# A change to a kernel

A Trainium2 kernel in raw Bass. Each change is traced through the code before it is run; then its result is given, and at the end why.

## The inputs

From the reference program:

~~~python
kernel_name = 'mk_recurrent_d1_jaxref_r8_af526f'
_drawn_inputs = setup_inputs
def setup_inputs(seed: int=0):
    np.random.seed(seed)
    _w = jnp.asarray
    def _L0_attn_setup():
        import jax, jax.numpy as jnp
        import numpy as np
        B_SZ, T, D_MODEL, N_STATE = (4, 512, 128, 32)
        D_FF = (int(8 / 3 * D_MODEL) + 7) // 8 * 8
        EPS = 1e-06
        def _rmsnorm(x, w):
            rms = jnp.sqrt(jnp.mean(x * x, axis=-1, keepdims=True) + EPS)
            return x / rms * w
        key = jax.random.key(seed)
        ks = jax.random.split(key, 8)
        return {'x': jax.random.normal(ks[0], (B_SZ, T, D_MODEL), dtype=jnp.float32), 'log_lambda': jax.random.normal(ks[1], (N_STATE,), dtype=jnp.float32) * 0.5 + 3.0, 'B_w': jax.random.normal(ks[2], (N_STATE, D_MODEL), dtype=jnp.float32) / np.sqrt(D_MODEL), 'C_w': jax.random.normal(ks[3], (D_MODEL, N_STATE), dtype=jnp.float32) / np.sqrt(N_STATE), 'D_skip': jnp.zeros((D_MODEL,), dtype=jnp.float32), 'ssm_norm_w': jnp.ones((D_MODEL,), dtype=jnp.float32), 'ffn_norm_w': jnp.ones((D_MODEL,), dtype=jnp.float32), 'w1': jax.random.normal(ks[4], (D_FF, D_MODEL), dtype=jnp.float32) / np.sqrt(D_MODEL), 'w2': jax.random.normal(ks[5], (D_MODEL, D_FF), dtype=jnp.float32) / np.sqrt(D_FF), 'w3': jax.random.normal(ks[6], (D_FF, D_MODEL), dtype=jnp.float32) / np.sqrt(D_MODEL)}
    _L0_attn_in = _L0_attn_setup()
    def _L0_ffn_setup():
        import jax, jax.numpy as jnp
        import numpy as np
        E = 8
        D = 128
        H = 256
        TOP_K = 2
        key = jax.random.key(seed)
        k_x, k_g, k_w1, k_w2 = jax.random.split(key, 4)
        B, S = (4, 256)
        inp = {'input': jax.random.normal(k_x, (B, S, D), dtype=jnp.float32), 'Wg': jax.random.normal(k_g, (D, E), dtype=jnp.float32) * 0.02, 'W1': jax.random.normal(k_w1, (E, D, H), dtype=jnp.float32) * 0.02, 'b1': jnp.zeros((E, H), dtype=jnp.float32), 'W2': jax.random.normal(k_w2, (E, H, D), dtype=jnp.float32) * 0.02, 'b2': jnp.zeros((E, D), dtype=jnp.float32)}
        return inp
    _L0_ffn_in = _L0_ffn_setup()
    _d = {'L0_attn_x': _L0_attn_in['x'], 'L0_attn_log_lambda': _L0_attn_in['log_lambda'], 'L0_attn_B_w': _L0_attn_in['B_w'], 'L0_attn_C_w': _L0_attn_in['C_w'], 'L0_attn_D_skip': _L0_attn_in['D_skip'], 'L0_attn_ssm_norm_w': _L0_attn_in['ssm_norm_w'], 'L0_attn_ffn_norm_w': _L0_attn_in['ffn_norm_w'], 'L0_attn_w1': _L0_attn_in['w1'], 'L0_attn_w2': _L0_attn_in['w2'], 'L0_attn_w3': _L0_attn_in['w3'], 'L0_ffn_Wg': _L0_ffn_in['Wg'], 'L0_ffn_W1': _L0_ffn_in['W1'], 'L0_ffn_b1': _L0_ffn_in['b1'], 'L0_ffn_W2': _L0_ffn_in['W2'], 'L0_ffn_b2': _L0_ffn_in['b2']}
    _x0 = _d['L0_attn_x']
    _d['L0_attn_x'] = jax.random.normal(jax.random.fold_in(jax.random.key(seed), 1), (16, 512, 128), dtype=_x0.dtype)
    del _x0
    return _d
def setup_inputs(seed=0):
    import zlib
    import numpy as np
    out = dict(_drawn_inputs(seed))
    spreads = {'L0_attn_D_skip': (0.0, 0.8),
     'L0_attn_ssm_norm_w': (1.0, 0.6),
     'L0_attn_ffn_norm_w': (1.0, 0.6),
     'L0_ffn_b1': (0.0, 0.313),
     'L0_ffn_b2': (0.0, 0.1)}
    factors = {}
    for name, (base, spread) in spreads.items():
        noise = np.random.default_rng([zlib.crc32(name.encode()), seed]).standard_normal(out[name].shape)
        drawn = base * np.exp(spread * noise) if base else spread * noise
        out[name] = jnp.asarray(drawn.astype(out[name].dtype))
    for name, factor in factors.items():
        out[name] = (out[name] * factor).astype(out[name].dtype)
    return out
~~~

## The kernel

This version passes the check below. Parts that the changes do not touch are left out, as marked.

~~~python
from contextlib import ExitStack
import concourse.bass as bass
from concourse import mybir
P = 128
D = 128
B = 16
T = 512
TT = T // P
TILES = B * TT
QUADS = B // 4
QT = 4 * TT
NS = 32
FF = 344
FC = (FF + P - 1) // P
E = 8
H = 256
HC = H // P
PAIRS = E * (E - 1) // 2
SLOT_TILES = (B * T + PAIRS * (P - 1)) // P
LN_EPS = 1e-5
RMS_EPS = 1e-6
OUTSIDE = B * T
X0, S0, U0, C0 = 0, D, 2 * D, 3 * D
S_LO, S_HI, C_LO, C_HI, TOKEN = C0, C0 + 1, C0 + 2, C0 + 3, C0 + 4
ROW = C0 + 5
# ... lines 26 to 34 stand in the diff
U32 = mybir.dt.uint32
I32 = mybir.dt.int32
# ... lines 37 to 39 left out
def chunk_rows(f):
    return min(P, FF - f * P)
# ... lines 42 to 48 stand in the diff
        def psum(name, shape):
            return ctx.enter_context(nc.psum_tensor(name, shape, F32))
        def sem(name):
            return ctx.enter_context(nc.semaphore(name))
        slots = nc.dram_tensor("slots", [SLOT_TILES * P, ROW], F32)
        rows = sb("rows", [P, TILES, ROW])
# ... lines 55 to 59 left out
        w2T = sb("w2T", [P, FC, D])
# ... lines 61 to 67 left out
        ones, ones_r = sb("ones", [P, P]), sb("ones_r", [P, P], F32R)
        warm = sb("warm", [P, 1])
        minus_half = sb("minus_half", [P, QT])
        pair_code, entry_no = sb("pair_code", [P, PAIRS]), sb("entry_no", [P, QUADS * PAIRS])
# ... lines 72 to 76 left out
        gap_square, var = sb("gap_square", [P, QT]), sb("var", [P, QT])
        minus_mean, var_eps, var_rms = sb("minus_mean", [P, TILES]), sb("var_eps", [P, TILES]), sb("var_rms", [P, TILES])
# ... lines 79 to 86 stand in the diff
        top, top_i = sb("top", [P, QT, 8]), sb("top_i", [P, QT, 8], U32)
        e1, e2, gap, gap_q = sb("e1", [P, QT]), sb("e2", [P, QT]), sb("gap", [P, QT]), sb("gap_q", [P, TILES])
# ... lines 89 to 94 left out
        carry, pages_now = sb("carry", [P, QUADS + 1, PAIRS]), sb("pages_now", [P, QUADS + 1, PAIRS])
# ... lines 96 to 104 left out
        square_of, msq, rz = sb("square_of", [P, TILES]), sb("msq", [P, TILES]), sb("rz", [P, TILES])
        z = [sb(f"z{i}", [P, TT, D]) for i in range(2)]
        squares = sb("squares", [P, TT, D])
        z_hi = [sb(f"z_hi{i}", [P, T], F32R) for i in range(2)]
        z_lo = [sb(f"z_lo{i}", [P, T], F32R) for i in range(2)]
        gate = [sb(f"gate{i}", [P, T]) for i in range(GATES)]
        w1_raw = gate[0][:, 0:FC * D].rearrange("p (c d) -> p c d", d=D)
        w3_raw = gate[1][:, 0:FC * D].rearrange("p (c d) -> p c d", d=D)
        w2_raw = gate[2][:, 0:FF]
        below_raw = gate[0][:, FC * D:T]
        D_row, ssm_row, Bw_raw, Cw_raw = z[1][:, 0], z[1][:, 1], z[1][0:NS, 2], z[1][:, 3]
        pair_code_i, pair_hi_i = (gate[3][:, i * PAIRS:(i + 1) * PAIRS].bitcast(I32) for i in range(2))
# ... lines 117 to 134 stand in the diff
            return rows[:, RING + t % RING, 2 * D:3 * D]
        def part_of(t):
            return rows[:, 2 * RING + t % RING, 0:D]
        def moe_of(t):
            return rows[:, 2 * RING + t % RING, D:2 * D]
        def silu_of(t):
            return rows[:, 2 * RING + t % RING, 2 * D:3 * D]
        def gated_of(t):
            return part_of(t)
        turn = psum("turn", [P, T])
        inp = psum("inp", [P, T])
        state = psum("state", [P, T])
        ffn = psum("ffn", [P, T])
        hid = [psum(f"hid{i}", [P, T]) for i in range(4)]
        wide, wide_T, moe, columns = hid[0:2], hid[2:4], [state, ffn], [turn, inp]
        x_loaded = [sem(f"x{g}_loaded") for g in range(B)]
        small_loaded, in_loaded, ffn_loaded = sem("small_loaded"), sem("in_loaded"), sem("ffn_loaded")
        W1_loaded, b1_loaded, W2_loaded = [sem(f"W1_loaded{k}") for k in range(2)], sem("b1_loaded"), sem("W2_loaded")
        b2_loaded = sem("b2_loaded")
        pad_made, pad_written, scattered = sem("pad_made"), sem("pad_written"), sem("scattered")
        pool_step, ident_made, pool_consts, dve_consts = sem("pool_step"), sem("ident_made"), sem("pool_consts"), sem("dve_consts")
        masks_made, tables_made, tokens_made = sem("masks_made"), sem("tables_made"), sem("tokens_made")
        bw_t, cw_t, in_w_made, C_hi_done, C_lo_done = sem("bw_t"), sem("cw_t"), sem("in_w_made"), sem("C_hi_done"), sem("C_lo_done")
        lam_tanh_done, lam_done, Dw_made = sem("lam_tanh_done"), sem("lam_done"), sem("Dw_made")
        ffn_w_t, ffn_hi, ffn_lo, w2T_done = sem("ffn_w_t"), sem("ffn_hi"), sem("ffn_lo"), sem("w2T_done")
        W1_shifted, W1_hi_done, W1_lo_done = sem("W1_shifted"), sem("W1_hi_done"), sem("W1_lo_done")
        stats_done, ln_step, var_done = sem("stats_done"), sem("ln_step"), sem("var_done")
        a_done, rstd_done, shift_done, q_step, q_done = sem("a_done"), sem("rstd_done"), sem("shift_done"), sem("q_step"), sem("q_done")
        u_act, u_dve, u_t, u_T_done = sem("u_act"), sem("u_dve"), sem("u_t"), sem("u_T_done")
        in_mm, in_copied, topped, routed = sem("in_mm"), sem("in_copied"), sem("topped"), sem("routed")
        route_step, gap_done, tanh_done, sign_done, hot_done = sem("route_step"), sem("gap_done"), sem("tanh_done"), sem("sign_done"), sem("hot_done")
        row_ends_done = sem("row_ends_done")
        bu_t, hs_done, hs_hi_done, hs_lo_done = sem("bu_t"), sem("hs_done"), sem("hs_hi_done"), sem("hs_lo_done")
# ... lines 168 to 176 stand in the diff
        slots_loaded = [sem(f"slots_loaded{i}") for i in range(RING)]
        stored = [sem(f"stored{i}") for i in range(RING)]
        x_t, x_hi_done, x_lo_done = sem("x_t"), sem("x_hi_done"), sem("x_lo_done")
        wide_mm, relu_act, relu_dve, wide_t, h_T_done = sem("wide_mm"), sem("relu_act"), sem("relu_dve"), sem("wide_t"), sem("h_T_done")
        moe_mm, part_done, moe_done, silu_done, gated_done, out_done = sem("moe_mm"), sem("part_done"), sem("moe_done"), sem("silu_done"), sem("gated_done"), sem("out_done")
        def tiles_of(quad):
            return slice(quad * QT, (quad + 1) * QT)
        def tile(g, j):
            return g * TT + j
        def turns(g):
            return turn if g < 4 and g % 2 == 0 else state
        def inps(g):
            return hid[0] if g < 4 and g % 2 == 1 else inp
        def states(k, j):
            return turn if k == 0 and j % 2 == 1 else state
        def z_ready(eng, g):
            if g < POOL_ZS:
# ... lines 194 to 201 stand in the diff
        @block.sync
        def _(sp):
            def load_x(g):
                sp.dma_start(rows[:, g * TT:(g + 1) * TT, X0:X0 + D],
                             x_v[g:g + 1].rearrange("o p j d -> p (o j) d")).then_inc(x_loaded[g], 16)
            def load_W1(k):
                of = slice(k * E // 2, (k + 1) * E // 2)
                sp.dma_start(W1_stage[:, of], W1[of].rearrange("e d h -> d e h")).then_inc(W1_loaded[k], 16)
                sp.dma_start(W1_row0[:, of], W1[of, 0:1, :].rearrange("e d h -> d e h")
                             .to_broadcast([P, E // 2, H])).then_inc(W1_loaded[k], 16)
# ... lines 212 to 214 left out
            for w, raw in ((w1, w1_raw), (w3, w3_raw)):
                sp.dma_start(raw[:, 0:FF // P, :], w[0:full, :].rearrange("(c p) d -> p c d", p=P)).then_inc(ffn_loaded, 16)
                sp.dma_start(raw[0:FF - full, FC - 1, :], w[full:FF, :]).then_inc(ffn_loaded, 16)
            sp.dma_start(w2_raw, w2).then_inc(ffn_loaded, 16)
# ... lines 219 to 226 left out
            sp.wait_ge(pad_made, 2)
            for n in range(0, SLOT_TILES, 13):
                sp.dma_start(slots.ap()[n * P:(n + 13) * P, :].rearrange("(n p) c -> p n c", p=P),
                             pad_row[:].unsqueeze(1).to_broadcast([P, 13, ROW])).then_inc(pad_written, 16)
            sp.wait_ge(W1_shifted, 2)
            sp.dma_start(W1_stage[0:1], b1.rearrange("(o e) h -> o e h", o=1)).then_inc(b1_loaded, 16)
            sp.dma_start(b2_all, b2.rearrange("(o e) d -> o e d", o=1).to_broadcast([P, E, D])).then_inc(b2_loaded, 16)
            sp.wait_ge(scattered, TILES * 16)
            for t in range(SLOT_TILES):
# ... lines 236 to 251 stand in the diff
            nc.gpsimd.memset(ones[:], 1.0).then_inc(pool_step, 1)
            pool.wait_ge(pool_step, 1)
            nc.gpsimd.affine_select(out=ident[:], in_=ident[:], compare_op=ALU.not_equal, fill=1.0, base=0,
                                    pattern=[[-1, P]], channel_multiplier=1).then_inc(ident_made, 1)
            nc.gpsimd.affine_select(out=below_raw, in_=ones[:], compare_op=ALU.is_gt, fill=0.0, base=0,
# ... lines 257 to 259 left out
            nc.gpsimd.iota(rows[:, :, TOKEN:TOKEN + 1].rearrange("p t o -> p (t o)").bitcast(I32), pattern=[[P, TILES]],
# ... lines 261 to 266 left out
            at = 0
# ... lines 268 to 274 left out
            def a_pow(k):
                of = tiles_of(k)
                pool.wait_ge(pool_step, 2)
                pool.wait_ge(var_done, k + 1)
                nc.gpsimd.tensor_tensor(a_all[:, of], var_rms[:, of], minus_half[:], ALU.pow).then_inc(a_done, 1)
                pool.wait_ge(a_done, k + 1)
                nc.gpsimd.tensor_tensor(shift[:, of], minus_mean[:, of], a_all[:, of], ALU.mult).then_inc(shift_done, 1)
            def rstd_pow(k):
                of = tiles_of(k)
                pool.wait_ge(var_done, k + 1)
                nc.gpsimd.tensor_tensor(rstd[:, of], var_eps[:, of], minus_half[:], ALU.pow).then_inc(rstd_done, 1)
            def norm_scales(k):
                of = tiles_of(k)
                pool.wait_ge(rstd_done, k + 1)
                nc.gpsimd.tensor_tensor(t1[:], var_eps[:, of], rstd[:, of], ALU.mult)
                nc.gpsimd.tensor_tensor(t2[:], var_rms[:, of], a_all[:, of], ALU.mult).then_inc(q_step, 1)
                pool.wait_ge(q_step, k + 1)
                nc.gpsimd.tensor_tensor(rrms[:, of], a_all[:, of], t1[:], ALU.mult)
                nc.gpsimd.tensor_tensor(q[:, of], rstd[:, of], t2[:], ALU.mult).then_inc(q_done, 1)
# ... lines 294 to 304 left out
            def row_ends(k):
# ... lines 306 to 311 left out
                nc.gpsimd.tensor_scalar(rows[:, of, S_HI], lean[:], -0.5, 0.5, ALU.mult, ALU.add).then_inc(lean_step, 1)
# ... lines 313 to 317 left out
                nc.gpsimd.tensor_copy(rows[:, of, U0], rrms[:, of]).then_inc(row_ends_done, 1)
            def z_scale_factor(first, groups, done):
                of = slice(first * TT, (first + groups) * TT)
                pool.wait_ge(squared, first + groups)
                nc.gpsimd.tensor_scalar(msq[:, of], square_of[:, of], 1.0 / D, RMS_EPS, ALU.mult, ALU.add).then_inc(msq_done, 1)
                pool.wait_ge(msq_done, done + 1)
                nc.gpsimd.tensor_tensor(rz[:, of], msq[:, of], minus_half[:, 0:groups * TT], ALU.pow).then_inc(rz_done, 1)
            def z_scale(g):
                of = slice(g * TT, (g + 1) * TT)
                pool.wait_ge(rz_done, g + 1)
                if g == 1:
                    pool.wait_ge(Dw_made, 1)
# ... lines 330 to 336 stand in the diff
                    pool.wait_ge(pad_written, 16 * 7)
# ... lines 338 to 349 stand in the diff
            rstd_pow(0)
            norm_scales(0)
            for g in range(4):
                v_tiles(g)
            a_pow(1)
            rstd_pow(1)
            norm_scales(1)
            row_ends(0)
# ... lines 358 to 364 stand in the diff
                if even:
                    for g in range(4 * quad, 4 * quad + 2):
                        v_tiles(g)
# ... lines 368 to 393 stand in the diff
            def store(t):
                pool.wait_ge(out_done, t + 1)
                nc.gpsimd.indirect_dma_start(
                    out_rows, bass.IndirectOffsetOnAxis(ap=row_of(t)[:, TOKEN:TOKEN + 1].bitcast(U32), axis=0),
                    out_of(t), None, bounds_check=B * T - 1, oob_is_err=False).then_inc(stored[t % RING], 16)
            for t in range(SLOT_TILES):
# ... lines 400 to 402 left out
            store(SLOT_TILES - 1)
            for i in range(RING):
                pool.wait_ge(stored[i], 16 * len(range(i, SLOT_TILES, RING)))
        @block.scalar
        def _(act):
# ... lines 408 to 410 left out
            act.dma_start(D_row, D_skip.rearrange("(o d) -> o d", o=1).to_broadcast([P, D])).then_inc(small_loaded, 16)
            act.dma_start(ssm_row, ssm_norm_w.rearrange("(o d) -> o d", o=1).to_broadcast([P, D])).then_inc(small_loaded, 16)
            act.dma_start(ffn_col[:], ffn_norm_w.rearrange("(d o) -> d o", o=1)).then_inc(small_loaded, 16)
            act.dma_start(Cw_raw.rearrange("d (b n) -> d b n", n=NS), C_w.unsqueeze(1).to_broadcast([D, 4, NS])).then_inc(small_loaded, 16)
# ... lines 415 to 433 left out
            def in_copy(g):
# ... lines 435 to 438 left out
                sums = inps(g)[:, 0:TT * IN_W].rearrange("p (j c) -> p j c", c=IN_W)
                nc.scalar.activation(bu_tok[:, :, g % 4, :], sums[:, :, 0:NS], ACT.Copy)
                nc.scalar.activation(logits[:, g % 4 * TT:(g % 4 + 1) * TT, :], sums[:, :, NS:IN_W], ACT.Copy).then_inc(in_copied, 1)
            def gap_to_tanh(k):
                act.wait_ge(gap_done, k + 1)
                nc.scalar.activation(gap_tanh[:, tiles_of(k)], gap_q[:, tiles_of(k)], ACT.Tanh, scale=0.5).then_inc(tanh_done, 1)
            def hs_high(k):
# ... lines 446 to 448 left out
                nc.scalar.activation(hs_hi[:], hs[:], ACT.Copy).then_inc(hs_hi_done, 1)
            def square(g):
                if g:
                    x1_ready(act, g)
                    act.wait_ge(squared, g)
                for j in range(TT):
# ... lines 455 to 461 stand in the diff
                if g >= 2:
                    act.wait_ge(hid_mm, 2 * FC * (g - 1))
                nc.scalar.activation(z_hi[g % 2][:], turn[:], ACT.Copy).then_inc(z_hi_done, 1)
            def silu(n):
                k = chunk_rows(n % FC)
                act.wait_ge(hid_mm, 2 * n + 1)
                if n >= GATES:
                    act.wait_ge(ffn_mm, n // FC - 1)
                nc.scalar.activation(gate[n % GATES][0:k, :], hid[n % 2 * 2][0:k, :], ACT.Silu).then_inc(gate_done, 1)
            def W1_high(k):
                of = slice(k * E // 2, (k + 1) * E // 2)
                act.wait_ge(b1_loaded, 16)
                nc.scalar.activation(W1_both[:, of, 0:H], W1_stage[:, of], ACT.Copy).then_inc(W1_hi_done, 1)
            act.wait_ge(small_loaded, 16 * 8)
            act.wait_ge(ffn_w_t, 1)
            for i in range(2):
                nc.scalar.activation(w13T_hi[i][:], hid[2 + i][:, 0:FF], ACT.Copy, scale=ffn_col[:, 0:1]).then_inc(ffn_hi, 1)
# ... lines 479 to 497 left out
            for c in range(FC):
                n = chunk_rows(c)
                made = nc.scalar.activation(w2T[0:n, c, :], ffn[0:n, c * D:(c + 1) * D], ACT.Copy)
# ... lines 501 to 507 left out
            u_tiles(5)
# ... lines 509 to 521 stand in the diff
                silu(3 * i)
                silu(3 * i + 1)
                if odd:
                    hs_high(quad)
                if even:
# ... lines 527 to 529 left out
                if i >= 1 and i + 1 < B:
# ... lines 531 to 550 left out
                if even:
# ... lines 552 to 554 left out
                if odd and quad + 1 < QUADS:
# ... lines 556 to 559 left out
                    square(8)
# ... lines 561 to 573 stand in the diff
                    act.wait_ge(wide_mm, t - 1)
                nc.scalar.activation(xT_hi[t % 2], columns[t % 2][:, 0:P], ACT.Copy).then_inc(x_hi_done, 1)
            def relu(t):
# ... lines 577 to 579 left out
                nc.scalar.activation(h[t % 2][:, 0:H], wide[t % 2][:, 0:H], ACT.Relu,
                                     scale=row_of(t)[:, C_LO:C_LO + 1]).then_inc(relu_act, 1)
            def h_T_copy(t):
# ... lines 583 to 585 left out
                nc.scalar.activation(h_T[t % 2][:], wide_T[t % 2][:], ACT.Copy).then_inc(h_T_done, 1)
# ... lines 587 to 592 left out
            for t in range(SLOT_TILES + 2):
                if t + 2 < SLOT_TILES:
# ... lines 595 to 597 left out
                if t + 1 < SLOT_TILES:
# ... lines 599 to 606 stand in the diff
            nc.vector.memset(C_lo[:].bitcast(F32), 0.0)
# ... lines 608 to 611 left out
            for at in (last_end, free, from_row):
                made = nc.vector.memset(at[:], 0.0)
# ... lines 614 to 619 left out
            def norm_factors(k):
                of = tiles_of(k)
                sums = [bn[:, of, i] for i in range(6)]
# ... lines 623 to 625 left out
                nc.vector.tensor_tensor(square_sum[:], sums[2], sums[5], ALU.add).then_inc(ln_step, 1)
# ... lines 627 to 644 left out
            def route(g):
                dve.wait_ge(in_copied, g + 1)
                if g % 4 == 0 and g:
                    dve.wait_ge(route_step, 3 * (g // 4) - 1)
                for j in range(TT):
                    made = nc.vector.max(top[:, g % 4 * TT + j, :], logits[:, g % 4 * TT + j, :])
                made.then_inc(topped, 1)
                dve.wait_ge(topped, g + 1)
                for j in range(TT):
                    made = nc.vector.max_index(top_i[:, g % 4 * TT + j, :], top[:, g % 4 * TT + j, :], logits[:, g % 4 * TT + j, :])
                made.then_inc(routed, 1)
            def route_gap(k):
                dve.wait_ge(routed, 4 * k + 4)
                nc.vector.tensor_copy(e1[:], top_i[:, :, 0])
                nc.vector.tensor_copy(e2[:], top_i[:, :, 1])
                nc.vector.tensor_tensor(gap[:], top[:, :, 0], top[:, :, 1], ALU.subtract).then_inc(route_step, 1)
                dve.wait_ge(route_step, 3 * k + 1)
                dve.wait_ge(q_done, k + 1)
                nc.vector.tensor_tensor(gap_q[:, tiles_of(k)], gap[:], q[:, tiles_of(k)], ALU.mult).then_inc(gap_done, 1)
                nc.vector.tensor_tensor(first_low[:], e1[:], e2[:], ALU.is_lt)
                nc.vector.tensor_tensor(e_low[:], e1[:], e2[:], ALU.min)
                nc.vector.tensor_tensor(e_high[:], e1[:], e2[:], ALU.max).then_inc(route_step, 1)
            def route_hot(k):
                dve.wait_ge(route_step, 3 * k + 2)
                dve.wait_ge(tables_made, 3)
                nc.vector.scalar_tensor_tensor(code[:, tiles_of(k)], e_low[:], float(E), e_high[:], ALU.mult, ALU.add).then_inc(route_step, 1)
                nc.vector.tensor_scalar(sign[:, tiles_of(k)], first_low[:], 2.0, -1.0, ALU.mult, ALU.add).then_inc(sign_done, 1)
                dve.wait_ge(route_step, 3 * k + 3)
                if k:
                    dve.wait_ge(rank_mm, k)
                nc.vector.tensor_tensor(one_hot[:, 0:QT, :], code[:, tiles_of(k)].unsqueeze(2).to_broadcast([P, QT, PAIRS]),
                                        pair_code[:].unsqueeze(1).to_broadcast([P, QT, PAIRS]), ALU.is_equal).then_inc(hot_done, 1)
# ... lines 677 to 701 left out
            def places(k):
# ... lines 703 to 711 left out
                nc.vector.tensor_reduce(place[:, tiles_of(k)], row_in, AX.X, ALU.add).then_inc(page_step, 1)
                dve.wait_ge(page_step, step + 10)
                nc.vector.tensor_copy(place_i[:, tiles_of(k)], place[:, tiles_of(k)]).then_inc(placed, 1)
            def next_pages(k):
                step = STEPS * k
                dve.wait_ge(page_step, step + 10)
                nc.vector.scalar_tensor_tensor(moved[:], page_counts[:, k, 1:PAIRS + 1], 0.0, page_ends[:, k, 1:PAIRS + 1],
                                               ALU.is_gt, ALU.mult).then_inc(page_step, 1)
                nc.vector.tensor_copy(page_counts[:, k + 1, 0:1], page_ends[:, k, PAIRS:PAIRS + 1])
                nc.vector.scalar_tensor_tensor(free[:], pages_now[:, k + 1, :], float(P), carry[:, k + 1, :], ALU.mult, ALU.subtract)
                dve.wait_ge(page_step, step + 11)
                nc.vector.tensor_tensor(last_end[:], last_end[:], moved[:], ALU.max).then_inc(page_step, 1)
                dve.wait_ge(page_step, step + 12)
                nc.vector.scalar_tensor_tensor(from_row[:], last_end[:], float(P), free[:], ALU.mult, ALU.subtract).then_inc(page_step, 1)
            def scan(k):
                dve.wait_ge(bu_t, k + 1)
                dve.wait_ge(lam_done, 1)
                nc.vector.tensor_tensor_scan(hs[:], lam[:, 0:1].to_broadcast([P, T]), state[:], 0.0, ALU.mult,
                                             ALU.add).then_inc(hs_done, 1)
            def hs_low(k):
# ... lines 732 to 754 stand in the diff
                nc.vector.tensor_tensor(z_lo[g % 2][:], turn[:], z_hi[g % 2][:].bitcast(F32), ALU.subtract).then_inc(z_lo_done, 1)
            def gate_value(n):
                k = chunk_rows(n % FC)
                dve.wait_ge(gate_done, n + 1)
                dve.wait_ge(hid_mm, 2 * n + 2)
# ... lines 760 to 788 stand in the diff
                nc.vector.tensor_tensor(W1_stage[:, of], W1_stage[:, of], W1_row0[:, of], ALU.subtract).then_inc(W1_shifted, 1)
            def W1_low(k):
                of = slice(k * E // 2, (k + 1) * E // 2)
# ... lines 792 to 794 left out
            def tile_table_of_pairs():
                entries = "p q c -> p (q c)"
                dve.wait_ge(page_step, STEPS * (QUADS - 1) + 10)
                nc.vector.tensor_scalar(passed_ends, page_ends[:, :, 1:PAIRS + 1], tile_no[:, 0:1], None, ALU.is_le).then_inc(table_step, 1)
                dve.wait_ge(table_step, 1)
                nc.vector.tensor_reduce(pair_of[:], passed_ends.rearrange(entries), AX.X, ALU.add).then_inc(table_step, 1)
# ... lines 801 to 855 left out
            route_hot(0)
# ... lines 857 to 863 left out
            stats(13)
# ... lines 865 to 876 stand in the diff
                    residual(quad - 1, 3)
                if i == 0:
# ... lines 879 to 909 stand in the diff
                    rank_rows(quad)
                    residual(quad, 2)
# ... lines 912 to 919 stand in the diff
                    tile_table_of_pairs()
                if i == 8:
                    expert_numbers()
                if 9 <= i < 11:
# ... lines 924 to 932 stand in the diff
                                        ALU.subtract).then_inc(x_lo_done, 1)
# ... lines 934 to 937 left out
            def combine(t, of):
                bias = [b2_all[:, bass.ds(of[k], 1), :].rearrange("p o d -> p (o d)") for k in range(2)]
                dve.wait_ge(moe_mm, t + 1)
                nc.vector.scalar_tensor_tensor(part_of(t), bias[0], row_of(t)[:, S_LO:S_LO + 1], moe[t % 2][:, 0:D],
                                               ALU.mult, ALU.add).then_inc(part_done, 1)
                dve.wait_ge(part_done, t + 1)
                nc.vector.scalar_tensor_tensor(moe_of(t), bias[1], row_of(t)[:, S_HI:S_HI + 1], part_of(t),
                                               ALU.mult, ALU.add).then_inc(moe_done, 1)
            def add_x(t):
                dve.wait_ge(gated_done, t + 1)
                nc.vector.tensor_tensor(out_of(t), gated_of(t), row_of(t)[:, X0:X0 + D], ALU.add).then_inc(out_done, 1)
# ... lines 949 to 954 left out
            for t in range(SLOT_TILES + 4):
# ... lines 956 to 962 left out
                if 2 <= t < SLOT_TILES + 2:
# ... lines 964 to 966 left out
                if t + 2 < SLOT_TILES:
# ... lines 968 to 979 stand in the diff
                pe.matmul(out_ap, w_hi, v_hi, start=True, stop=False)
                pe.matmul(out_ap, w_hi, v_lo, start=False, stop=False)
                return pe.matmul(out_ap, w_lo, v_hi, start=False, stop=True)
            def u_transpose(g):
                if g == 2 or g == 3:
                    pe.wait_ge(u_T_done, g - 1)
                if g >= 4:
                    pe.wait_ge(u_T_done, g)
                    pe.wait_ge(x1_done, g // 4 * TT)
# ... lines 989 to 993 left out
            def in_product(g):
# ... lines 995 to 999 left out
                for j in range(TT):
                    at = j * IN_W
# ... lines 1002 to 1028 left out
            def z_transpose(g):
                if g:
                    pe.wait_ge(z_lo_done, g)
                else:
                    pe.wait_ge(x1_done, TT)
# ... lines 1034 to 1037 left out
            def hidden(g, f):
# ... lines 1039 to 1044 left out
                for i in range(2):
                    cols = slice(f * P, f * P + k)
                    three(hid[n % 2 * 2 + i][0:k, :], w13T_hi[i][:, cols], w13T_lo[i][:, cols], z_hi[g % 2][:],
                          z_lo[g % 2][:]).then_inc(hid_mm, 1)
            def ffn_product(g, tiles):
                if 0 in tiles:
                    pe.wait_ge(gv_done, (g + 1) * FC)
# ... lines 1052 to 1066 stand in the diff
            pe.transpose(hid[0][:, 0:NS], Bw_raw, ident[0:NS, 0:NS]).then_inc(bw_t, 1)
            pe.wait_ge(ffn_loaded, 16 * 5)
# ... lines 1069 to 1073 left out
            for c in range(FC):
                k = chunk_rows(c)
                made = pe.transpose(ffn[0:k, c * D:(c + 1) * D], w2_raw[:, c * P:c * P + k], ident[:])
# ... lines 1077 to 1092 left out
            pe.wait_ge(w2T_done, 1)
            for j in range(TT):
# ... lines 1095 to 1101 stand in the diff
                last = i % 2 == 0 and 2 <= i <= 2 * (QUADS - 1)
                hidden(i, 0)
                if last:
                    state_output(quad - 1, 3)
                if odd:
                    bu_transpose(quad)
                hidden(i, 1)
                if even:
# ... lines 1110 to 1123 stand in the diff
                    in_product(4 * quad + 1)
                if odd:
                    state_output(quad, 0)
                hidden(i, 2)
                if even:
                    u_transpose(4 * quad + 3)
                    in_product(4 * quad + 2)
                    in_product(4 * quad + 3)
                if odd:
                    state_output(quad, 1)
                    rank_products(quad, i - 1)
                    state_output(quad, 2)
                if i == 7:
# ... lines 1137 to 1145 stand in the diff
                    pe.wait_ge(x_lo_done, t - 1)
                pe.transpose(columns[t % 2][:, 0:P], row_of(t)[:, U0:U0 + D], ident[:]).then_inc(x_t, 1)
            def first_product(t, of):
# ... lines 1149 to 1151 left out
                for k in range(2):
                    at = wide[t % 2][:, k * H:(k + 1) * H]
# ... lines 1154 to 1182 left out
            for t in range(-1, SLOT_TILES + 1):
# ... lines 1184 to 1190 left out
                if t >= 0 and t + 2 < SLOT_TILES:
                    x_transpose(t + 2)
                if t + 1 < SLOT_TILES:
                    first_product(t + 1, of[t + 1])
                if 0 <= t < SLOT_TILES:
# ... lines 1196 to 1204 stand in the diff
_OUTS = [((B, T, D), 'float32')]
# ... lines 1206 to 1223 left out
~~~

## The check

Each version is built for the chip and then run in the instruction-level simulator with its race detector on. The run must end, and the outputs must be finite and agree with the reference within bounds. A version can fail by a data race, a semaphore race, a deadlock, NaN or inf, wrong values, a read of memory that it has not written, or a refusal by the build. The simulator fills memory that was never written with NaN and refuses most reads of bytes that still belong to an earlier tile.

## Change 1, to the kernel above

~~~diff
--- before.py
+++ after.py
@@ -26,9 +26,7 @@
 IN_W = NS + E
 RING = 16
 GATES = 2 * FC
-POOL_ZS = 4
-DELAYED = 1
-EARLY = B - DELAYED
+POOL_ZS = 8
 STEPS = 13
 F32 = mybir.dt.float32
 F32R = mybir.dt.float32r
@@ -42,7 +40,6 @@
 def build(nc, x, log_lambda, B_w, C_w, D_skip, ssm_norm_w, ffn_norm_w, w1, w2, w3, Wg, W1, b1, W2, b2, out):
     x_v = x.rearrange("b (j p) d -> b p j d", p=P)
     out_rows = out.rearrange("b t d -> (b t) d")
-    out_v = out.rearrange("b (j p) d -> b p j d", p=P)
     with ExitStack() as ctx:
         def sb(name, shape, dt=F32):
             return ctx.enter_context(nc.sbuf_tensor(name, shape, dt))
@@ -79,8 +76,7 @@
         a_all, rstd = sb("a_all", [P, TILES]), sb("rstd", [P, TILES])
         t1, t2 = sb("t1", [P, QT]), sb("t2", [P, QT])
         shift, q, rrms = sb("shift", [P, TILES]), sb("q", [P, TILES]), sb("rrms", [P, TILES])
-        u_T_both = sb("u_T", [P, 2, T])
-        u_T = [u_T_both[:, i] for i in range(2)]
+        u_T = [sb(f"u_T{i}", [P, T]) for i in range(2)]
         bu_tok, logits = sb("bu_tok", [P, TT, 4, NS]), sb("logits", [P, QT, E])
         hs = sb("hs", [P, T])
         hs_hi, hs_lo = sb("hs_hi", [P, T], F32R), sb("hs_lo", [P, T], F32R)
@@ -117,18 +113,8 @@
         entry_no_i = gate[3][:, 2 * PAIRS:(2 + QUADS) * PAIRS].bitcast(I32)
         h, h_T = gate[0:2], gate[2:4]
         b2_all = W1_row0[:, 0:E * D // H].rearrange("p a (b d) -> p (a b) d", d=D)
-        xT_hi = [hs_hi[:, i * P:(i + 1) * P] for i in range(2)]
-        xT_lo = [hs_lo[:, i * P:(i + 1) * P] for i in range(2)]
-        def x1_of(g):
-            if g >= EARLY:
-                return u_T_both[:, g - EARLY].rearrange("p (j d) -> p j d", d=D)
-            return rows[:, g * TT:(g + 1) * TT, S0:S0 + D]
-        def x_again(g):
-            return rows[:, g * TT:(g + 1) * TT, X0:X0 + D]
-        def g_again(g):
-            return rows[:, g * TT:(g + 1) * TT, U0:U0 + D]
-        def out_again(g):
-            return rows[:, g * TT:(g + 1) * TT, S0:S0 + D]
+        xT_hi = [z_hi[i][:, 0:P] for i in range(2)]
+        xT_lo = [z_lo[i][:, 0:P] for i in range(2)]
         def row_of(t):
             return rows[:, t % RING, :]
         def out_of(t):
@@ -168,9 +154,7 @@
         rank_mm, rank_read, lean_step = sem("rank_mm"), sem("rank_read"), sem("lean_step")
         v_factor, v_done, c_mm, x1_done = sem("v_factor"), sem("v_done"), sem("c_mm"), sem("x1_done")
         table_step, tile_table, tile_table_t, experts_done = sem("table_step"), sem("tile_table"), sem("tile_table_t"), sem("experts_done")
-        page_step, placed, emptied = sem("page_step"), sem("placed"), sem("emptied")
-        x_back, g_back, base_step = [sem(f"x{g}_back") for g in range(EARLY, B)], [sem(f"g{g}_back") for g in range(EARLY, B)], sem("base_step")
-        base_made, finished, out_written = sem("base_made"), sem("finished"), sem("out_written")
+        page_step, placed = sem("page_step"), sem("placed")
         squared, msq_done, rz_done, z_pool, z_dve = sem("squared"), sem("msq_done"), sem("rz_done"), sem("z_pool"), sem("z_dve")
         z_t, z_hi_done, z_lo_done = sem("z_t"), sem("z_hi_done"), sem("z_lo_done")
         hid_mm, gate_done, gv_done, ffn_mm, s_done = sem("hid_mm"), sem("gate_done"), sem("gv_done"), sem("ffn_mm"), sem("s_done")
@@ -194,8 +178,8 @@
                 eng.wait_ge(z_pool, g + 1)
             else:
                 eng.wait_ge(z_dve, g - POOL_ZS + 1)
-        SCATTERS = {2: (0,), 3: (1, 2), 5: (3, 4), 6: (5,), 7: (15, 6), 8: (7,), 9: (8,), 10: (9,), 11: (10,), 12: (11,),
-                    13: (12,), 14: (13,), 15: (14,)}
+        SCATTERS = {2: (0,), 3: (1, 2), 5: (3, 4), 6: (5,), 7: (6,), 8: (7,), 9: (8,), 10: (9,), 11: (10,), 12: (11,), 13: (12,),
+                    14: (13,), 15: (14,)}
         def x1_ready(eng, g):
             eng.wait_ge(x1_done, (g // 4 + 1) * TT)
         block = ctx.enter_context(nc.Block())
@@ -236,16 +220,6 @@
                 if t >= RING:
                     sp.wait_ge(stored[t % RING], 16 * (t // RING))
                 sp.dma_start(row_of(t), slots.ap()[t * P:(t + 1) * P, :]).then_inc(slots_loaded[t % RING], 16)
-            for g in range(EARLY, B):
-                sp.dma_start(x_again(g), x_v[g:g + 1].rearrange("o p j d -> p (o j) d")).then_inc(x_back[g - EARLY], 16)
-            for i in range(RING):
-                sp.wait_ge(stored[i], 16 * len(range(i, SLOT_TILES, RING)))
-            for g in range(EARLY, B):
-                sp.dma_start(g_again(g), out_v[g:g + 1].rearrange("o p j d -> p (o j) d")).then_inc(g_back[g - EARLY], 16)
-            for g in range(EARLY, B):
-                sp.wait_ge(finished, g - EARLY + 1)
-                sp.dma_start(out_v[g:g + 1].rearrange("o p j d -> p (o j) d"), out_again(g)).then_inc(out_written, 16)
-            sp.wait_ge(out_written, 16 * DELAYED)
         @block.gpsimd
         def _(pool):
             nc.gpsimd.memset(ident[:], 0.0)
@@ -330,7 +304,7 @@
                     pool.wait_ge(cw_t, 1)
                 if g >= 2:
                     pool.wait_ge(z_t, g - 1)
-                nc.gpsimd.tensor_tensor(z[g % 2][:], x1_of(g), rz[:, of].unsqueeze(2).to_broadcast([P, TT, D]),
+                nc.gpsimd.tensor_tensor(z[g % 2][:], rows[:, of, S0:S0 + D], rz[:, of].unsqueeze(2).to_broadcast([P, TT, D]),
                                         ALU.mult).then_inc(z_pool, 1)
             def scatter(g):
                 if g == 0:
@@ -338,12 +312,12 @@
                     pool.wait_ge(tokens_made, 1)
                 pool.wait_ge(placed, g // 4 + 1)
                 pool.wait_ge(row_ends_done, g // 4 + 1)
-                if g < EARLY:
-                    pool.wait_ge(s_done, g + 1)
-                else:
-                    pool.wait_ge(emptied, 2)
                 for j in range(TT):
                     t = tile(g, j)
+                    if j == 0:
+                        pool.wait_ge(s_done, g + 1)
+                    elif g == B - 1 and j == TT // 2:
+                        pool.wait_ge(s_done, g + 2)
                     nc.gpsimd.indirect_dma_start(slots.ap(), bass.IndirectOffsetOnAxis(ap=place_i[:, t:t + 1], axis=0),
                                                  rows[:, t, :], None).then_inc(scattered, 16)
             a_pow(0)
@@ -358,7 +332,7 @@
             for g in range(2):
                 z_scale_factor(g, 1, g)
                 z_scale(g)
-            for i in range(EARLY):
+            for i in range(B):
                 quad = i // 2 + 1
                 even = i % 2 == 0 and quad < QUADS
                 odd = i % 2 == 1 and quad < QUADS
@@ -368,26 +342,25 @@
                 if i + 2 < POOL_ZS:
                     z_scale_factor(i + 2, 1, i + 2)
                     z_scale(i + 2)
-                if POOL_ZS <= i + 2 < 8:
-                    z_scale_factor(i + 2, 1, i + 2)
                 if even:
                     for g in range(4 * quad + 2, 4 * quad + 4):
                         v_tiles(g)
+                if i == 0:
+                    rstd_pow(2)
+                    norm_scales(2)
+                    a_pow(3)
+                if i == 1:
+                    rstd_pow(3)
+                    norm_scales(3)
                 if i == 6:
-                    z_scale_factor(8, 4, 8)
+                    z_scale_factor(8, 4, POOL_ZS)
                 if i == 9:
-                    z_scale_factor(12, 4, 9)
-                if even and quad + 1 < QUADS:
-                    a_pow(quad + 1)
-                if odd and quad + 1 < QUADS:
-                    rstd_pow(quad + 1)
-                    norm_scales(quad + 1)
+                    z_scale_factor(12, 4, POOL_ZS + 1)
                 if odd:
                     row_ends(quad)
                 for g in SCATTERS.get(i, ()):
                     scatter(g)
-            for g in SCATTERS[EARLY]:
-                scatter(g)
+            scatter(B - 1)
             def gated(t):
                 pool.wait_ge(silu_done, t + 1)
                 nc.gpsimd.tensor_tensor(gated_of(t), row_of(t)[:, S0:S0 + D], silu_of(t), ALU.mult).then_inc(gated_done, 1)
@@ -455,7 +428,7 @@
                     t = tile(g, j)
                     if g == 0:
                         act.wait_ge(x1_done, j + 1)
-                    made = nc.scalar.activation(squares[:, j, :], x1_of(g)[:, j, :], ACT.Square, accum_out=square_of[:, t:t + 1])
+                    made = nc.scalar.activation(squares[:, j, :], rows[:, t, S0:S0 + D], ACT.Square, accum_out=square_of[:, t:t + 1])
                 made.then_inc(squared, 1)
             def z_high(g):
                 act.wait_ge(z_t, g + 1)
@@ -509,13 +482,7 @@
             z_high(1)
             u_tiles(6)
             u_tiles(7)
-            def empty_rows():
-                x1_ready(act, B - 1)
-                delayed = slice(EARLY * TT, B * TT)
-                fill = ones[:].unsqueeze(1).to_broadcast([P, DELAYED * TT, D])
-                nc.scalar.activation(rows[:, delayed, S0:S0 + D], fill, ACT.Copy).then_inc(emptied, 1)
-                nc.scalar.activation(rows[:, delayed, X0:X0 + D], fill, ACT.Copy, scale=0.0).then_inc(emptied, 1)
-            def ffn_steps(i):
+            for i in range(B):
                 quad = i // 2 + 1
                 even = i % 2 == 0 and quad < QUADS
                 odd = i % 2 == 1 and quad < QUADS
@@ -561,13 +528,9 @@
                 if i == 5:
                     for g in range(9, 12):
                         square(g)
-                if i == 6:
-                    empty_rows()
                 if 7 <= i < 9:
                     square(2 * i - 2)
                     square(2 * i - 1)
-            for i in range(EARLY):
-                ffn_steps(i)
             def x_high(t):
                 act.wait_ge(x_t, t + 1)
                 if t >= 2:
@@ -599,8 +562,6 @@
                     relu(t + 1)
                 if t < SLOT_TILES:
                     h_T_copy(t)
-            for i in range(EARLY, B):
-                ffn_steps(i)
         @block.vector
         def _(dve):
             nc.vector.memset(C_hi[:].bitcast(F32), 0.0)
@@ -732,23 +693,16 @@
                 dve.wait_ge(hs_hi_done, k + 1)
                 nc.vector.tensor_tensor(hs_lo[:], hs[:], hs_hi[:].bitcast(F32), ALU.subtract).then_inc(hs_lo_done, 1)
             def residual(k, j):
-                def some(first, n):
-                    return rows[:].rearrange("p (g j) c -> p g j c", j=TT)[:, first:first + n, j, S0:S0 + D]
+                at = rows[:].rearrange("p (g j) c -> p g j c", j=TT)[:, 4 * k:4 * k + 4, j, S0:S0 + D]
                 if j == 0:
                     dve.wait_ge(v_done, 4 * k + 4)
                 dve.wait_ge(c_mm, 4 * k + j + 1)
-                sums = states(k, j)[:].rearrange("p (g d) -> p g d", d=D)
-                if k < QUADS - 1:
-                    nc.vector.tensor_tensor(some(4 * k, 4), sums, some(4 * k, 4), ALU.add).then_inc(x1_done, 1)
-                else:
-                    kept = u_T_both[:].rearrange("p g (j d) -> p g j d", d=D)[:, 0:DELAYED, j, :]
-                    nc.vector.tensor_tensor(some(4 * k, 4 - DELAYED), sums[:, 0:4 - DELAYED], some(4 * k, 4 - DELAYED), ALU.add)
-                    nc.vector.tensor_tensor(kept, sums[:, 4 - DELAYED:4], some(EARLY, DELAYED), ALU.add).then_inc(x1_done, 1)
+                nc.vector.tensor_tensor(at, states(k, j)[:].rearrange("p (g d) -> p g d", d=D), at, ALU.add).then_inc(x1_done, 1)
             def z_scale(g):
                 of = slice(g * TT, (g + 1) * TT)
-                dve.wait_ge(rz_done, g + 1 if g < 8 else 9 if g < 12 else 10)
+                dve.wait_ge(rz_done, POOL_ZS + (1 if g < 12 else 2))
                 dve.wait_ge(z_t, g - 1)
-                nc.vector.tensor_tensor(z[g % 2][:], x1_of(g), rz[:, of].unsqueeze(2).to_broadcast([P, TT, D]),
+                nc.vector.tensor_tensor(z[g % 2][:], rows[:, of, S0:S0 + D], rz[:, of].unsqueeze(2).to_broadcast([P, TT, D]),
                                         ALU.mult).then_inc(z_dve, 1)
             def z_low(g):
                 dve.wait_ge(z_hi_done, g + 1)
@@ -760,29 +714,14 @@
                 nc.vector.tensor_tensor(gate[n % GATES][0:k, :], hid[n % 2 * 2 + 1][0:k, :], gate[n % GATES][0:k, :],
                                         ALU.mult).then_inc(gv_done, 1)
             def second_residual(g):
-                at = x1_of(g)
+                at = rows[:, g * TT:(g + 1) * TT, S0:S0 + D]
                 dve.wait_ge(ffn_mm, g + 1)
                 nc.vector.tensor_tensor(at, ffn[:].rearrange("p (j d) -> p j d", d=D), at, ALU.add).then_inc(s_done, 1)
-            def gate_again(g):
-                k = g - EARLY
-                dve.wait_ge(g_back[k], 16)
-                dve.wait_ge(x_back[k], 16)
-                dve.wait_ge(s_done, g + 1)
-                nc.vector.tensor_tensor(out_again(g), x1_of(g), g_again(g), ALU.mult).then_inc(base_step, 1)
-                dve.wait_ge(base_step, k + 1)
-                nc.vector.tensor_tensor(out_again(g), out_again(g), x_again(g), ALU.add).then_inc(finished, 1)
-            def base_of_last(g):
-                dve.wait_ge(g_back[g - EARLY], 16)
-                dve.wait_ge(x_back[g - EARLY], 16)
-                nc.vector.tensor_tensor(x1_of(g), x1_of(g), g_again(g), ALU.mult).then_inc(base_step, 1)
-                dve.wait_ge(base_step, DELAYED)
-                nc.vector.tensor_tensor(x1_of(g), x1_of(g), x_again(g), ALU.add).then_inc(base_made, 1)
-            def finish_last(g):
-                dve.wait_ge(ffn_mm, g + 1)
-                nc.vector.tensor_tensor(out_again(g), ffn[:].rearrange("p (j d) -> p j d", d=D), g_again(g), ALU.mult).then_inc(s_done, 1)
-                dve.wait_ge(base_made, 1)
-                dve.wait_ge(s_done, B)
-                nc.vector.tensor_tensor(out_again(g), out_again(g), x1_of(g), ALU.add).then_inc(finished, 1)
+            def second_residual_of_half(g, k):
+                half = slice(k * TT // 2, (k + 1) * TT // 2)
+                at = rows[:, g * TT:(g + 1) * TT, S0:S0 + D][:, half]
+                dve.wait_ge(ffn_mm, g + 1 + k)
+                nc.vector.tensor_tensor(at, (state, ffn)[k][:].rearrange("p (j d) -> p j d", d=D)[:, half], at, ALU.add).then_inc(s_done, 1)
             def W1_shift(k):
                 of = slice(k * E // 2, (k + 1) * E // 2)
                 dve.wait_ge(W1_loaded[k], 32)
@@ -865,12 +804,13 @@
             z_low(1)
             stats(14)
             stats(15)
-            def ffn_steps(i):
+            for i in range(B):
                 quad = i // 2 + 1
                 even = i % 2 == 0 and quad < QUADS
                 odd = i % 2 == 1 and quad < QUADS
                 last = i % 2 == 0 and 2 <= i <= 2 * (QUADS - 1)
                 if odd:
+                    route_hot(quad)
                     scan(quad)
                 gate_value(3 * i)
                 if last:
@@ -879,31 +819,30 @@
                     rank_rows(0)
                     page_counting(0)
                 gate_value(3 * i + 1)
+                if odd:
+                    hs_low(quad)
                 if last:
                     places(quad - 1)
                     if quad < QUADS:
                         next_pages(quad - 1)
-                if odd:
-                    hs_low(quad)
                 if even:
                     route(4 * quad)
                 if i >= 1 and i + 1 < B:
                     z_low(i + 1)
                 if odd:
                     residual(quad, 0)
-                    route_gap(quad)
-                if i and i != EARLY:
+                if i:
                     second_residual(i - 1)
-                if odd:
-                    route_hot(quad)
-                if even:
-                    route(4 * quad + 1)
                 if i == 0:
                     places(0)
                     next_pages(0)
+                if even:
+                    route(4 * quad + 1)
                 if odd:
                     residual(quad, 1)
                 gate_value(3 * i + 2)
+                if i >= POOL_ZS - 2 and i + 2 < B:
+                    z_scale(i + 2)
                 if even:
                     route(4 * quad + 2)
                 if odd:
@@ -912,8 +851,7 @@
                     page_counting(quad)
                 if even:
                     route(4 * quad + 3)
-                if i >= POOL_ZS - 2 and i + 2 < B:
-                    z_scale(i + 2)
+                    route_gap(quad)
                 if i == 0:
                     norm_factors(3)
                 if i == 6:
@@ -924,9 +862,8 @@
                     W1_shift(i - 9)
                 if 12 <= i < 14:
                     W1_low(i - 12)
-            for i in range(EARLY):
-                ffn_steps(i)
-            second_residual(EARLY - 1)
+            for k in range(2):
+                second_residual_of_half(B - 1, k)
             def x_low(t):
                 dve.wait_ge(x_hi_done, t + 1)
                 nc.vector.tensor_tensor(xT_lo[t % 2], columns[t % 2][:, 0:P], xT_hi[t % 2].bitcast(F32),
@@ -968,12 +905,6 @@
                     x_low(t + 2)
                 if t + 1 < SLOT_TILES:
                     relu(t + 1)
-            for i in range(EARLY, B):
-                ffn_steps(i)
-            for g in range(EARLY, B - 1):
-                gate_again(g)
-            base_of_last(B - 1)
-            finish_last(B - 1)
         @block.tensor
         def _(pe):
             def three(out_ap, w_hi, w_lo, v_hi, v_lo):
@@ -1052,15 +983,14 @@
                     pe.wait_ge(rank_read, min((g + 1) // 2 + 1, QUADS))
                     if g:
                         pe.wait_ge(s_done, g)
-                    if g == EARLY:
-                        pe.wait_ge(part_done, SLOT_TILES)
+                bank = state if g == B - 1 and 0 in tiles else ffn
                 for j in tiles:
                     of = slice(j * P, (j + 1) * P)
                     for f in range(FC):
                         n, k = g * FC + f, chunk_rows(f)
-                        made = pe.matmul(ffn[:, j * D:(j + 1) * D], gate[n % GATES][0:k, of], w2T[0:k, f, :],
+                        made = pe.matmul(bank[:, j * D:(j + 1) * D], gate[n % GATES][0:k, of], w2T[0:k, f, :],
                                          start=(f == 0), stop=(f == FC - 1))
-                if TT - 1 in tiles:
+                if TT - 1 in tiles or g == B - 1:
                     made.then_inc(ffn_mm, 1)
             pe.wait_ge(ident_made, 1)
             pe.wait_ge(in_loaded, 16 * 3)
@@ -1095,7 +1025,7 @@
                 state_output(0, j)
             z_transpose(0)
             z_transpose(1)
-            def ffn_steps(i):
+            for i in range(B):
                 quad = i // 2 + 1
                 even = i % 2 == 0 and quad < QUADS
                 odd = i % 2 == 1 and quad < QUADS
@@ -1110,14 +1040,14 @@
                     u_transpose(4 * quad)
                 if i == 0:
                     rank_products(0, -1)
-                if i and i != EARLY:
+                if i:
                     ffn_product(i - 1, range(0, TT // 2))
                 if even:
                     u_transpose(4 * quad + 1)
                     in_product(4 * quad)
                 if i >= 1 and i + 1 < B:
                     z_transpose(i + 1)
-                if i and i != EARLY:
+                if i:
                     ffn_product(i - 1, range(TT // 2, TT))
                 if even:
                     u_transpose(4 * quad + 2)
@@ -1137,9 +1067,8 @@
                     pe.wait_ge(tile_table, 1)
                     pe.transpose(inp[0:1, 0:P], tile_lo[:], ident[:])
                     pe.transpose(inp[0:1, P:2 * P], tile_hi[:], ident[:]).then_inc(tile_table_t, 1)
-            for i in range(EARLY):
-                ffn_steps(i)
-            ffn_product(EARLY - 1, range(TT))
+            ffn_product(B - 1, range(0, TT // 2))
+            ffn_product(B - 1, range(TT // 2, TT))
             def x_transpose(t):
                 pe.wait_ge(slots_loaded[t % RING], 16 * (t // RING + 1))
                 if t >= 2:
@@ -1196,9 +1125,6 @@
                     wide_transpose(t)
                 if t >= 1:
                     second_product(t - 1, of[t - 1])
-            for i in range(EARLY, B):
-                ffn_steps(i)
-            ffn_product(B - 1, range(TT))
 _INS = ['L0_attn_x', 'L0_attn_log_lambda', 'L0_attn_B_w', 'L0_attn_C_w', 'L0_attn_D_skip', 'L0_attn_ssm_norm_w',
         'L0_attn_ffn_norm_w', 'L0_attn_w1', 'L0_attn_w2', 'L0_attn_w3', 'L0_ffn_Wg', 'L0_ffn_W1', 'L0_ffn_b1',
         'L0_ffn_W2', 'L0_ffn_b2']
~~~

### Trace

1. The hunks in diff order.
 - Constants: `POOL_ZS` goes 4 to 8; `DELAYED` and `EARLY` go. `out_v` goes.
 - `u_T` becomes two `[P, T]` buffers of the same total size.
 - `xT_hi`/`xT_lo` move from `hs_hi`/`hs_lo` to `z_hi`/`z_lo`. The helpers `x1_of`, `x_again`, `g_again` and `out_again` go.
 - Semaphores `emptied`, `x_back`, `g_back`, `base_step`, `base_made`, `finished`, `out_written` go. `SCATTERS` loses its early entry for 15.
 - sync: the tail that reloaded x and rewrote the output goes.
 - gpsimd: `z_scale` reads `rows`; `scatter` waits on `s_done` for every group. The loop runs over B; the `a_pow`/`rstd_pow`/`norm_scales` calls are rearranged; the last scatter is `scatter(B - 1)`.
 - scalar: `square` reads `rows`; `empty_rows` goes; one loop over B.
 - vector: `residual`, `z_scale` and `second_residual` are simplified, halves are added for group 15, `route_hot`/`route_gap`/`hs_low`/`z_scale` move, and the late steps go.
 - tensor: group 15's first half goes to bank `state`, its second to `ffn`; `ffn_mm` rises twice for it.

2. The small renames. `u_T` keeps 2 × 512 fp32 per partition. `xT_hi[i] = z_hi[i][:, 0:P]` is F32R, as `hs_hi` was, and `z_hi` is `[P, T]`, so the slice fits. Its last readers on TensorE are `hidden(14, 2)` for i = 0 and `hidden(15, 2)` for i = 1, issued ahead of the x transposes. `x_high` waits for `x_t`, and MATMULs complete in program order by the Trainium skill's TensorE page, so that overwrite is ordered.

3. Counts for group 15. `ffn_product(15, 0..1)` increments `ffn_mm` to 16 because of `or g == B - 1`, and the second call takes it to 17. DVE waits `g + 1 + k` = 16, then 17. `s_done` is 15 after group 14, then 16 and 17. `scatter(15)` waits 16 for tiles j = 0, 1 and 17 at j = 2. Each wait matches the half that writes those tiles of `rows`.

4. Is bank `state` free when the first half writes it? `residual(3, 3)` is the last read of it by the recurrence and runs on DVE at i = 6. The product waits `gv_done` = 48, incremented by DVE instructions much later in its strict FIFO, which themselves follow `z_low` and the x1 chain. TensorE also waits `s_done` ≥ 15, and those additions come from the same later stretch of DVE. No collision shows.

5. `rz_done`. The pool calls `z_scale_factor(g, 1, g)` for g = 0..7: two before the loop and six for i = 0..5. That gives 8. At i = 6 the call with `done` = 8 gives 9; at i = 9 `done` = 9 gives 10. DVE waits 9 for g = 8..11 and 10 for g = 12..15. These agree. DVE's first `z_scale` is at i = 6, g = 8.

6. `route_gap(quad)` now runs at even i, after `route(4 * quad + 3)`. At i = 0 it waits `q_done` ≥ 2, produced by `norm_scales(1)` before the pool loop. At i = 2 it needs `q_done` ≥ 3, so `norm_scales(2)` at pool i = 0 has to finish. That leads to the rearranged pool calls.

7. The pool's factor calls, listed in full. Printed before the loop: `a_pow(0)`, `rstd_pow(0)`, `norm_scales(0)`, `v_tiles` 0..3, `a_pow(1)`, `rstd_pow(1)`, `norm_scales(1)`, `row_ends(0)`, then the two z scales. Removed from the loop:
 `if even and quad + 1 < QUADS: a_pow(quad + 1)`.
 With QUADS = 4 that gave `a_pow(2)` at i = 0 and `a_pow(3)` at i = 2. Added at i = 0: `rstd_pow(2)`, `norm_scales(2)`, `a_pow(3)`; at i = 1: `rstd_pow(3)`, `norm_scales(3)`. Is `a_pow(2)` made anywhere? The line numbers 349 to 393 are all accounted for by printed lines and hunks, and no call for 2 is among them. The left-out lines 294 to 304 stand where `v_tiles` is defined; they are unchanged, and the old text supplied `a_pow(2)` from the removed line. So quad 2 has no `a_pow`.

8. Consequence one. `norm_scales(2)` executes
 `nc.gpsimd.tensor_tensor(t2[:], var_rms[:, of], a_all[:, of], ALU.mult)` with `of` = tiles 32..47. The only printed writer of `a_all` is `a_pow(k)` on its own quad's tiles; only 0..31 have been written. `a_all` is its own `sb` tensor with no alias printed. The read hits bytes never written, which the simulator holds as NaN. The next instruction also reads `a_all[:, of]` into `rrms`.

9. Is that read reached? At pool i = 0, `v_tiles(4)`..`(7)` use quad 1's `q`, made by `norm_scales(1)`. `z_scale(2)` waits `rz_done` ≥ 3 and `z_t` ≥ 1, as in the old order at i = 0. `rstd_pow(2)` waits `var_done` ≥ 3, the value the old `a_pow(2)` awaited at the same place. `rstd_done` becomes 3 on the third call, satisfying `norm_scales(2)`. Nothing blocks before the bad read.

10. Consequence two, just behind it. `a_pow(3)` waits `var_done` ≥ 4, supplied by `norm_factors(3)` at the end of DVE's i = 0. It then increments `a_done` for the third time only (calls 0, 1, 3), so `a_done` = 3, and executes `pool.wait_ge(a_done, k + 1)` with k = 3, that is 4. No other increment is printed. The pool would stop there for ever; `shift_done` would stay 2, and the u tiles of quad 2 would have no shift.

11. Remaining place: removing the sync tail also removes `emptied` and the DVE waits on `x_back` and `g_back`; no printed user of those names remains. The pool's final waits on `stored` still close the output.

12. Weighing. The riskiest-looking parts, the split last group and the z buffers, close. The omitted `a_pow(2)` is certain on every schedule. It first shows as the read of `a_all[:, 32:48]` that nothing wrote; the hang on `a_done` ≥ 4 follows on the same queue. The forecast is a failure met first as the unwritten read. A check that let both the unwritten read and its NaN through would instead report the hang.

Verdict before the run: it reads memory that it has not written, or goes out of bounds (chance of passing: 3 in 100).

### Result

The version read memory that it had not written, or went out of bounds.

~~~text
RuntimeError: Attempt to read data for sbuf tensor a_all (id: 47) accessed memory that's uninitialized
~~~

## Trying a fix

Step 7 found it: the change removed the loop's a_pow(quad + 1) and restored only a_pow(3). The message's a_all is read unwritten by norm_scales(2), columns 32 to 47. One a_pow(2) before rstd_pow(2) supplies both those columns and the missing a_done increment of step 10.

~~~diff
--- before.py
+++ after.py
@@ -347,4 +347,5 @@
                         v_tiles(g)
                 if i == 0:
+                    a_pow(2)
                     rstd_pow(2)
                     norm_scales(2)
~~~

The new call writes a_all and shift for quad 2 before norm_scales(2), and the awaited rstd_done of 3 follows it on the Pool queue. It needs var_done of 3, which rstd_pow(2) already needed. The a_done and shift_done counts become 3, then 4, so a_pow(3) can finish. No storage is added. The remaining risk is a second fault in the split last group or in left-out waits guarding the state bank and the reused gates; that risk looks small. Chance of passing: 89 in 100.

The patched version passed the check.

The run confirms that the added call removes the unwritten read and that the Pool queue passes the wait in `a_pow(3)`; the patched version was not run on a chip. The patch cures the fault and gives up no part of the change. Between `rstd_pow(2)` and `norm_scales(2)` the call would serve as well by the code, which no run tested.

## Why change 1 failed

By the message and the code, every column of `a_all` that an instruction reads must have been written by an earlier one. Before the change the `even` trips of the Pool loop supplied each later quad's columns, one trip ahead of the `norm_scales` call that reads them.

The count has its own rule: the wait in `a_pow(k)` for `a_done` of k + 1 ends only once k + 1 calls of `a_pow` have incremented it, whichever indices they carried. A chip would be harmed by that too, since by the code the Pool queue stops in `a_pow(3)` (not run on a chip).

The trace in hindsight. The forecast was right, and by the true cause. Step 7 decided it by listing every `a_pow` call, and step 8 found the unwritten read. Step 7 places the left-out lines 294 to 304 at the definition of `v_tiles`, which is an inference, but the passing run bears out that the missing call was the fault. What `v_tiles` reads, in step 9, is not printed either, and the forecast does not turn on it. The second fault, the wait in step 10, was never reached in the failing run; the patched version does not have it, because four calls give a count of 4. The patched version keeps the split of the last group and the new `xT_hi` and `xT_lo`, so the closures in steps 2 to 5 held in the simulator.

To carry over. When a loop-indexed call such as `a_pow(quad + 1)` is replaced by calls with literal indices, list every index the old loop produced and check that each still occurs before its first reader, and that the semaphore count the later calls await is still reached.
